# Segment sum: preparing one-hots for a group's further tiles ahead of the matmul, and pacing the expert-weight loads

A Trainium2 kernel in raw Bass, reviewed for correctness before it was run.

## The reference

~~~python
import numpy as np
import jax
import jax.numpy as jnp
def _softmax(x, axis=-1):
    return jax.nn.softmax(x, axis=axis)
def _gelu(x):
    return jax.nn.gelu(x, approximate=True)
def _silu(x):
    return jax.nn.silu(x)
def _sigmoid(x):
    return jax.nn.sigmoid(x)
def _layernorm(x, axis=-1, eps=1e-05):
    m = jnp.mean(x, axis=axis, keepdims=True)
    v = jnp.var(x, axis=axis, keepdims=True)
    return (x - m) / jnp.sqrt(v + eps)
def _scatter_add(tgt, idx, src, axis=0):
    return tgt.at[idx].add(src)
def _segment_sum(src, seg, n):
    return jax.ops.segment_sum(src, seg, n)
kernel_name = 'mk_gnn_ffn_d2_gnn_r32_798d24'
def setup_inputs(seed: int=0):
    np.random.seed(seed)
    _w = jnp.asarray
    def _rec_inputs():
        import jax
        import jax.numpy as jnp
        _gk = jax.random.key(seed)
        x = -0.0002117 + 1 * jax.random.normal(jax.random.fold_in(_gk, 1), (3125, 256), jnp.float32)
        _s = jax.random.randint(jax.random.fold_in(_gk, 2), (25000,), 0, 3125, jnp.int32)
        _d = jax.random.randint(jax.random.fold_in(_gk, 3), (25000,), 0, 3125, jnp.int32)
        _loop = jnp.arange(3125, dtype=jnp.int32)
        src = jnp.concatenate([_s, _d, _loop])
        dst = jnp.concatenate([_d, _s, _loop])
        _o = jnp.argsort(dst, stable=True)
        src = src[_o]
        dst = dst[_o]
        edge_type_20 = jax.random.randint(jax.random.fold_in(_gk, 12), (53125,), 0, 20, jnp.int32)
        edge_weight1 = jax.random.uniform(jax.random.fold_in(_gk, 13), (53125, 1), jnp.float32, 0.0, 0.999998)
        return (x, src, dst, edge_type_20, edge_weight1)
    x, src, dst, edge_type_20, edge_weight1 = _rec_inputs()
    def _L0_gnn_setup():
        import jax, jax.numpy as jnp
        import numpy as np
        N_NODES = 3125
        N_EDGES = 100000
        D_IN = 256
        D_OUT = 256
        key = jax.random.key(seed)
        k1, k2, k3, k4 = jax.random.split(key, 4)
        x = jax.random.normal(k1, (N_NODES, D_IN), dtype=jnp.float32)
        edge_row = jax.random.randint(k2, (N_EDGES,), 0, N_NODES, dtype=jnp.int32)
        edge_col = jax.random.randint(k3, (N_EDGES,), 0, N_NODES, dtype=jnp.int32)
        bound = float(np.sqrt(6.0 / D_IN))
        weight = jax.random.uniform(k4, (D_IN, D_OUT), dtype=jnp.float32, minval=-bound, maxval=bound)
        bias = jnp.zeros((D_OUT,), dtype=jnp.float32)
        return {'x': x, 'edge_row': edge_row, 'edge_col': edge_col, 'weight': weight, 'bias': bias}
    _L0_gnn_all = _L0_gnn_setup()
    _L0_gnn_in = {k: v for k, v in _L0_gnn_all.items() if k in ('weight', 'bias')}
    del _L0_gnn_all
    def _L0_ffn_setup():
        import math
        import jax, jax.numpy as jnp
        import numpy as np
        CAPACITY_FACTOR = 1.25
        TOP_K = 2
        LN_EPS = 1e-05
        def _layer_norm(x, gamma, beta):
            mu = jnp.mean(x, axis=-1, keepdims=True)
            var = jnp.var(x, axis=-1, keepdims=True)
            return (x - mu) * jax.lax.rsqrt(var + LN_EPS) * gamma + beta
        key = jax.random.key(seed)
        ks = jax.random.split(key, 4)
        B, S, D, F, E = (8, 128, 256, 512, 8)
        x = jax.random.normal(ks[0], (B, S, D), dtype=jnp.float32)
        Wr = jax.random.normal(ks[1], (D, E), dtype=jnp.float32) / np.sqrt(D)
        br = jnp.zeros((E,), jnp.float32)
        W1 = jax.random.normal(ks[2], (E, D, F), dtype=jnp.float32) / np.sqrt(D)
        b1 = jnp.zeros((E, F), jnp.float32)
        W2 = jax.random.normal(ks[3], (E, F, D), dtype=jnp.float32) / np.sqrt(F)
        b2 = jnp.zeros((E, D), jnp.float32)
        gamma = jnp.ones((D,), jnp.float32)
        beta = jnp.zeros((D,), jnp.float32)
        return {'x': x, 'Wr': Wr, 'br': br, 'W1': W1, 'b1': b1, 'W2': W2, 'b2': b2, 'gamma': gamma, 'beta': beta}
    _L0_ffn_all = _L0_ffn_setup()
    _L0_ffn_in = {k: v for k, v in _L0_ffn_all.items() if k in ('Wr', 'br', 'W1', 'b1', 'W2', 'b2', 'gamma', 'beta')}
    del _L0_ffn_all
    def _L1_gnn_setup():
        import jax, jax.numpy as jnp
        import numpy as np
        N_NODES = 10000
        N_EDGES = 10000
        NUM_RELS = 20
        IN_FEAT = 256
        OUT_FEAT = 256
        key = jax.random.key(seed)
        k1, k2, k3, k4, k5, k6 = jax.random.split(key, 6)
        h = jax.random.normal(k1, (N_NODES, IN_FEAT), dtype=jnp.float32)
        gain = float(np.sqrt(2.0))
        limit = gain * float(np.sqrt(6.0 / (IN_FEAT + OUT_FEAT)))
        weight = jax.random.uniform(k2, (NUM_RELS, IN_FEAT, OUT_FEAT), dtype=jnp.float32, minval=-limit, maxval=limit)
        norm = jax.random.uniform(k3, (N_EDGES, 1), dtype=jnp.float32)
        edge_src = jax.random.randint(k4, (N_EDGES,), 0, N_NODES, dtype=jnp.int32)
        edge_dst = jax.random.randint(k5, (N_EDGES,), 0, N_NODES, dtype=jnp.int32)
        rel_type = jax.random.randint(k6, (N_EDGES,), 0, NUM_RELS, dtype=jnp.int32)
        return {'h': h, 'weight': weight, 'norm': norm, 'edge_src': edge_src, 'edge_dst': edge_dst, 'rel_type': rel_type}
    _L1_gnn_all = _L1_gnn_setup()
    _L1_gnn_in = {k: v for k, v in _L1_gnn_all.items() if k in ('weight',)}
    del _L1_gnn_all
    def _L1_ffn_setup():
        import jax, jax.numpy as jnp
        import numpy as np
        C = 256
        HID = 1024
        E = 8
        TEMP = 1.0
        key = jax.random.key(seed)
        ks = jax.random.split(key, 7)
        x = jax.random.normal(ks[0], (8, 512, C), dtype=jnp.float32)
        W1 = jax.random.normal(ks[1], (C, HID), dtype=jnp.float32) * 0.02
        b1 = jnp.zeros((HID,), dtype=jnp.float32)
        Wg = jax.random.normal(ks[2], (HID, E), dtype=jnp.float32) * 0.02
        bg = jnp.zeros((E,), dtype=jnp.float32)
        Wd = jax.random.normal(ks[3], (E, HID, C), dtype=jnp.float32) * 0.02
        bd = jnp.zeros((E, C), dtype=jnp.float32)
        return {'x': x, 'W1': W1, 'b1': b1, 'Wg': Wg, 'bg': bg, 'Wd': Wd, 'bd': bd}
    _L1_ffn_all = _L1_ffn_setup()
    _L1_ffn_in = {k: v for k, v in _L1_ffn_all.items() if k in ('W1', 'b1', 'Wg', 'bg', 'Wd', 'bd')}
    del _L1_ffn_all
    return {'x': x, 'src': src, 'dst': dst, 'edge_type_20': edge_type_20, 'edge_weight1': edge_weight1, 'L0_gnn_weight': _L0_gnn_in['weight'], 'L0_gnn_bias': _L0_gnn_in['bias'], 'L0_ffn_Wr': _L0_ffn_in['Wr'], 'L0_ffn_br': _L0_ffn_in['br'], 'L0_ffn_W1': _L0_ffn_in['W1'], 'L0_ffn_b1': _L0_ffn_in['b1'], 'L0_ffn_W2': _L0_ffn_in['W2'], 'L0_ffn_b2': _L0_ffn_in['b2'], 'L0_ffn_gamma': _L0_ffn_in['gamma'], 'L0_ffn_beta': _L0_ffn_in['beta'], 'L1_gnn_weight': _L1_gnn_in['weight'], 'L1_ffn_W1': _L1_ffn_in['W1'], 'L1_ffn_b1': _L1_ffn_in['b1'], 'L1_ffn_Wg': _L1_ffn_in['Wg'], 'L1_ffn_bg': _L1_ffn_in['bg'], 'L1_ffn_Wd': _L1_ffn_in['Wd'], 'L1_ffn_bd': _L1_ffn_in['bd']}
def reference(x, src, dst, edge_type_20, edge_weight1, L0_gnn_weight, L0_gnn_bias, L0_ffn_Wr, L0_ffn_br, L0_ffn_W1, L0_ffn_b1, L0_ffn_W2, L0_ffn_b2, L0_ffn_gamma, L0_ffn_beta, L1_gnn_weight, L1_ffn_W1, L1_ffn_b1, L1_ffn_Wg, L1_ffn_bg, L1_ffn_Wd, L1_ffn_bd):
    import jax
    import jax.numpy as jnp
    def _L0_gnn_ref(x, edge_row, edge_col, weight, bias):
        import jax, jax.numpy as jnp
        import numpy as np
        N_NODES = 3125
        N_EDGES = 100000
        D_IN = 256
        D_OUT = 256
        support = x @ weight
        gathered = jnp.take(support, edge_col, axis=0)
        out = jax.ops.segment_sum(gathered, edge_row, num_segments=N_NODES)
        return out + bias
    def _L0_ffn_ref(x, Wr, br, W1, b1, W2, b2, gamma, beta):
        import math
        import jax, jax.numpy as jnp
        import numpy as np
        CAPACITY_FACTOR = 1.25
        TOP_K = 2
        LN_EPS = 1e-05
        def _layer_norm(x, gamma, beta):
            mu = jnp.mean(x, axis=-1, keepdims=True)
            var = jnp.var(x, axis=-1, keepdims=True)
            return (x - mu) * jax.lax.rsqrt(var + LN_EPS) * gamma + beta
        B, S, D = x.shape
        E = Wr.shape[1]
        N = B * S
        K = TOP_K
        logits = jnp.mean(x, axis=1) @ Wr + br
        routing_weights = jax.nn.softmax(logits, axis=-1)
        capacity = float(math.ceil(N * CAPACITY_FACTOR / E))
        expected_loads = routing_weights.sum(axis=0) * (N / B)
        scale = jnp.where(expected_loads > capacity, capacity / expected_loads, 1.0)
        routing_weights = jax.nn.softmax(routing_weights * scale, axis=-1)
        rw_tok = jnp.broadcast_to(routing_weights[:, None, :], (B, S, E)).reshape(N, E)
        top_w, top_i = jax.lax.top_k(rw_tok, K)
        top_w = jax.nn.softmax(top_w, axis=-1)
        xf = x.reshape(N, D)
        h = jax.nn.gelu(jnp.einsum('nd,edf->enf', xf, W1) + b1[:, None, :], approximate=False)
        y = jnp.einsum('enf,efd->end', h, W2) + b2[:, None, :]
        w_dense = jnp.zeros((N, E), x.dtype).at[jnp.arange(N)[:, None], top_i].add(top_w)
        out = jnp.einsum('ne,end->nd', w_dense, y).reshape(B, S, D)
        out = _layer_norm(out + x, gamma, beta)
        return out
    def _L1_gnn_ref(h, weight, norm, edge_src, edge_dst, rel_type):
        import jax, jax.numpy as jnp
        import numpy as np
        N_NODES = 10000
        N_EDGES = 10000
        NUM_RELS = 20
        IN_FEAT = 256
        OUT_FEAT = 256
        h_all = jnp.einsum('ni,rio->nro', h, weight)
        msg = h_all[edge_src, rel_type] * norm
        agg = jax.ops.segment_sum(msg, edge_dst, num_segments=h.shape[0])
        return jax.nn.relu(agg)
    def _L1_ffn_ref(x, W1, b1, Wg, bg, Wd, bd):
        import jax, jax.numpy as jnp
        import numpy as np
        C = 256
        HID = 1024
        E = 8
        TEMP = 1.0
        orig_shape = x.shape
        xf = x.reshape(-1, orig_shape[-1])
        H = jax.nn.gelu(xf @ W1 + b1, approximate=False)
        probs = jax.nn.softmax((H @ Wg + bg) / TEMP, axis=-1)
        assign = jnp.argmax(probs, axis=-1)
        out = jnp.zeros_like(xf)
        for e in range(Wd.shape[0]):
            y = H @ Wd[e] + bd[e]
            sel = (assign == e)[:, None]
            out = out + jnp.where(sel, probs[:, e:e + 1] * y, 0.0)
        return out.reshape(orig_shape)
    x = x + _L0_gnn_ref(_layernorm(x, axis=-1), src, dst, L0_gnn_weight, L0_gnn_bias)
    x = x + _L0_ffn_ref(_layernorm(x, axis=-1)[None], L0_ffn_Wr, L0_ffn_br, L0_ffn_W1, L0_ffn_b1, L0_ffn_W2, L0_ffn_b2, L0_ffn_gamma, L0_ffn_beta)[0]
    x = x + _L1_gnn_ref(_layernorm(x, axis=-1), L1_gnn_weight, edge_weight1, src, dst, edge_type_20)
    x = x + _L1_ffn_ref(_layernorm(x, axis=-1)[None], L1_ffn_W1, L1_ffn_b1, L1_ffn_Wg, L1_ffn_bg, L1_ffn_Wd, L1_ffn_bd)[0]
    return x
_drawn_inputs = setup_inputs
def setup_inputs(seed=0):
    import zlib
    import numpy as np
    out = dict(_drawn_inputs(seed))
    spreads = {'L0_gnn_bias': (0.0, 0.46),
     'L0_ffn_br': (0.0, 0.1),
     'L0_ffn_b1': (0.0, 0.8),
     'L0_ffn_b2': (0.0, 0.8),
     'L0_ffn_gamma': (1.0, 0.2),
     'L0_ffn_beta': (0.0, 0.53),
     'L1_ffn_b1': (0.0, 0.8),
     'L1_ffn_bg': (0.0, 0.8),
     'L1_ffn_bd': (0.0, 0.8)}
    factors = {'L0_ffn_Wr': 8.0, 'L1_ffn_W1': 8.0, 'L1_ffn_Wg': 8.0, 'L1_ffn_Wd': 8.0}
    for name, (base, spread) in spreads.items():
        noise = np.random.default_rng([zlib.crc32(name.encode()), seed]).standard_normal(out[name].shape)
        drawn = base * np.exp(spread * noise) if base else spread * noise
        out[name] = jnp.asarray(drawn.astype(out[name].dtype))
    for name, factor in factors.items():
        out[name] = (out[name] * factor).astype(out[name].dtype)
    return out
~~~

## The kernel before

This version passed the check below.

Parts that the change does not touch are left out, as marked.

~~~python
from contextlib import ExitStack
import concourse.bass as bass
from concourse import mybir
F32 = mybir.dt.float32
F32R = mybir.dt.float32r
I32 = mybir.dt.int32
ALU = mybir.AluOpType
ACT = mybir.ActivationFunctionType
AX = mybir.AxisListType
P = 128
N = 3125
D = 256
KD = D // P
NT = -(-N // P)
LAST = N - (NT - 1) * P
U = 5
IT = NT // U
NP = NT * P
E = 53125
CH = 4
GE = CH * P
NG = -(-E // GE)
ELAST = E - (NG - 1) * GE
RING = 4
R = 20
RP = R // 2
NE = 8
F0, F1 = 512, 1024
K0, K1 = F0 // P, F1 // P
ST = (N - NE) // P + NE
SC = 4
EPS = 1e-5
CAP = float(-(-N * 5 // (4 * NE)))
assert NT == U * IT and NG % RING == 0 and ST % (2 * SC) == 0
def build(nc, x, src, dst, rel, ew, wg, bias, wr, br, w1, b1, w2, b2, gamma, beta,
          wrel, v1, c1, vg, cg, wd, bd, out):
    ctx = ExitStack()
    def sb(name, shape, dt=F32):
        return ctx.enter_context(nc.sbuf_tensor(name, shape, dt))
    def sem(name):
        return ctx.enter_context(nc.semaphore(name))
    def ds(i, n):
        return bass.ds(i, n)
    def scratch(part):
        def run():
            with ExitStack() as own:
                part(lambda name, shape, dt=F32: own.enter_context(nc.sbuf_tensor(name, shape, dt)))
        return run
    support_d = nc.dram_tensor("support_d", (N, D), F32).ap()
    rel_d = nc.dram_tensor("rel_d", (N, R * D), F32).ap()
    rel_rows = rel_d.rearrange("n (r d) -> (n r) d", r=R)
    sorted_d = nc.dram_tensor("sorted_d", (ST * P, D), F32).ap()
    y_d = nc.dram_tensor("y_d", (ST * P, D), F32).ap()
# ... lines 54 to 61 left out
    iota_row = sb("iota_row", [P, P])
    tile_base = sb("tile_base", [P, NT])
    iota_i = sb("iota_i", [P, P], I32)
    base_i = sb("base_i", [P, NT], I32)
# ... lines 66 to 81 left out
    srcrel_i = sb("srcrel_i", [P, CH, NG], I32)
    dst_f = sb("dst_f", [P, CH, NG])
    dst_rel = sb("dst_rel", [P, CH, NG + 1])
    ew_f = sb("ew_f", [P, CH, NG])
    idx_slot = sb("idx_slot", [P, RING, CH], I32)
    spans = sb("spans", [1, 3, NG + 1], I32)
    bank = [ctx.enter_context(nc.psum_tensor(f"bank{i}", [P, 512], F32)) for i in range(8)]
    def tslot(u):
        return bank[u][:, 0:D]
    s_wd, s_v1, s_bd = sem("wd_loaded"), sem("v1_loaded"), sem("bd_loaded")
    s_zero = sem("sorted_d_zeroed")
# ... lines 93 to 108 left out
    def load_and_constants():
        s_x, s_small, s_const = sem("x_loaded"), sem("small_loaded"), sem("const_step")
        s_ci, s_pad = sem("iota_written"), sem("x_padding_zeroed")
        with nc.Block() as block:
# ... lines 113 to 142 left out
            def _(dve):
                nc.vector.memset(x_all[:, NT - 1, :], 0.0).then_inc(s_pad, 1)
                dve.wait_ge(s_ci, 2)
                nc.vector.tensor_copy(iota_row[:, :], iota_i[:, :])
                nc.vector.tensor_copy(tile_base[:, :], base_i[:, :])
    @scratch
    def edges(own):
        raw = own("raw", [P, 3, GE], I32)
        ef = own("ef", [P, 4, GE])
        SRC, SRCREL, DST, EW = range(4)
        lim = own("lim", [P, 2])
        cmpr = own("cmpr", [P, 2, NT - 1])
        tiles = own("tiles", [P, 3])
        first_row = own("first_row", [1, NG])
        s_pad, s_in, s_step = sem("edge_padding"), sem("edges_loaded"), sem("edge_step")
        s_f, s_t, s_tab, s_ev = sem("edge_rows_ready"), sem("edges_transposed"), sem("spans_summed"), sem("edge_copies")
        with nc.Block() as block:
# ... lines 160 to 172 left out
            def _(dve):
# ... lines 174 to 185 left out
                for m in range(2):
                    link(nc.vector.tensor_scalar(cmpr[0:NG, m, :], tile_base[0:NG, 1:NT], lim[0:NG, m:m + 1], None,
                                                 ALU.is_le))
                link(nc.vector.tensor_reduce(tiles[0:NG, 0:2], cmpr[0:NG, :, :], AX.X, ALU.add))
                nc.vector.tensor_tensor(tiles[0:NG, 2:3], tiles[0:NG, 1:2], tiles[0:NG, 0:1], ALU.subtract)\
                    .then_inc(s_f, 1)
                dve.wait_ge(s_t, 4)
                nc.vector.tensor_copy(src_i[:, :, :].rearrange("p j g -> p (j g)"), bank[SRC][:, 0:CH * NG])
                nc.vector.tensor_copy(srcrel_i[:, :, :].rearrange("p j g -> p (j g)"), bank[SRCREL][:, 0:CH * NG])
                nc.vector.tensor_copy(dst_f[:, :, :].rearrange("p j g -> p (j g)"), bank[DST][:, 0:CH * NG])\
                    .then_inc(s_ev, 1)
                nc.vector.memset(dst_rel[:, :, NG:NG + 1], 0.0)
                nc.vector.tensor_copy(ew_f[:, :, :].rearrange("p j g -> p (j g)"), bank[EW][:, 0:CH * NG])
                dve.wait_ge(s_tab, 1)
                nc.vector.tensor_copy(spans[:, :, 0:NG], bank[4][0:1, 0:3 * NG].rearrange("a (k g) -> a k g", k=3))
                nc.vector.memset(spans[:, :, NG:NG + 1], 0)
                nc.vector.tensor_scalar(first_row[:, :], bank[4][0:1, NG:2 * NG], -float(P), None, ALU.mult)\
                    .then_inc(s_ev, 1)
                dve.wait_ge(s_tab, 2)
                dve.wait_ge(s_ev, 2)
                nc.vector.tensor_tensor(dst_rel[:, :, 0:NG], dst_f[:, :, :],
                                        bank[5][:, None, 0:NG].to_broadcast([P, CH, NG]), ALU.add)
            @block.tensor
            def _(pe):
# ... lines 210 to 215 left out
                pe.wait_ge(s_f, 2)
                nc.tensor.matmul(bank[4][0:1, 0:NG], tiles[0:NG, 2:3], before[0:NG, 0:NG], start=True, stop=True)
                nc.tensor.matmul(bank[4][0:1, NG:2 * NG], tiles[0:NG, 0:1], ident[0:NG, 0:NG], start=True, stop=True)
                nc.tensor.matmul(bank[4][0:1, 2 * NG:3 * NG], tiles[0:NG, 2:3], ident[0:NG, 0:NG],
                                 start=True, stop=True).then_inc(s_tab, 1)
                pe.wait_ge(s_ev, 2)
                nc.tensor.matmul(bank[5][:, 0:NG], ones[0:1, :], first_row[:, :], start=True, stop=True)\
                    .then_inc(s_tab, 1)
    def join_stats(link, st, m, v, t):
        link(nc.vector.tensor_tensor(m, st[:, :, 1], st[:, :, 4], ALU.add))
        link(nc.vector.tensor_tensor(t, st[:, :, 1], st[:, :, 4], ALU.subtract))
        link(nc.vector.tensor_scalar(m, m, 0.5, None, ALU.mult))
        link(nc.vector.tensor_tensor(t, t, t, ALU.mult))
# ... lines 229 to 231 left out
    def row_stats(dve, tag):
# ... lines 233 to 242 left out
        link(nc.vector.tensor_tensor(rstd[:, NT - 1:NT], rstd[:, NT - 1:NT], valid[:, :], ALU.mult))
    def normalise(to, of, w):
        return nc.vector.tensor_scalar(to, of[:, ds(w, 1), :].rearrange("p a d -> p (a d)"), mean[:, ds(w, 1)], rstd[:, ds(w, 1)],
                                       ALU.subtract, ALU.mult)
    def three_products(to, terms):
        for i, (ah, al, bh, bl) in enumerate(terms):
            nc.tensor.matmul(to, ah, bh, start=(i == 0), stop=False)
            nc.tensor.matmul(to, ah, bl, start=False, stop=False)
            last = nc.tensor.matmul(to, al, bh, start=False, stop=(i == len(terms) - 1))
        return last
    def transposes(u, b=None):
        for k in range(KD):
            last = nc.tensor.transpose(tslot(u if b is None else b)[:, k * P:(k + 1) * P], xn[:, u, k * P:(k + 1) * P], ident[:, :])
        return last
    @scratch
    def support(own):
# ... lines 259 to 308 left out
                with pe.Fori(1, IT) as it:
                    one_pass(it, False)
            @block.scalar
            def _(act):
                def one_pass(it, first):
                    for u in range(U):
                        w = it * U + u
                        act.wait_ge(s_T, w + 1)
                        if not first:
                            act.wait_ge(s_mm, w - U + 1)
                        nc.scalar.copy(xT[:, u, :, :].rearrange("p k n -> p (k n)"), tslot(u % 3)).then_inc(s_xT, 1)
                one_pass(0, True)
                with act.Fori(1, IT) as it:
                    one_pass(it, False)
            @block.sync
            def _(sp):
                with sp.Fori(0, IT - 1) as it:
                    for u in range(U):
                        w = it * U + u
                        sp.wait_ge(s_row, w + 1)
                        sp.dma_start(support_d[ds(w * P, P), :], rows[:, u, :]).then_inc(s_out[u], 16)
                for u in range(U):
                    w = (IT - 1) * U + u
                    n = min(P, N - w * P)
                    sp.wait_ge(s_row, w + 1)
                    sp.dma_start(support_d[w * P:w * P + n, :], rows[0:n, u, :]).then_inc(s_out[u], 16)
                for u in range(U):
                    sp.wait_ge(s_out[u], 16 * IT)
    def segment_sum(tag, table, index, weighted, acc, fresh, meanwhile):
        with ExitStack() as mine:
            def own(name, shape, dt=F32):
                return mine.enter_context(nc.sbuf_tensor(f"{tag}_{name}", shape, dt))
            segment_sum_program(own, tag, table, index, weighted, acc, fresh, meanwhile)
    def segment_sum_program(own, tag, table, index, weighted, acc, fresh, meanwhile):
        head = own("head", [P, RING, CH, D], F32R)
        rest = own("rest", [P, 2, CH, D], F32R)
        onehot = own("onehot", [P, 3, CH, P], F32R)
        dst_rel2 = own("dst_rel2", [P, CH])
        s_idx, s_got = sem(f"{tag}_indices_ready"), [sem(f"{tag}_rows_gathered{s}") for s in range(RING)]
        s_go = sem(f"{tag}_gathers_started")
        s_head, s_rest = sem(f"{tag}_heads_ready"), sem(f"{tag}_rests_ready")
        s_hot = sem(f"{tag}_onehot_ready")
        s_sum, s_acc, s_used = sem(f"{tag}_summed"), sem(f"{tag}_added"), sem(f"{tag}_group_used")
        s_rel2, s_hot2 = sem(f"{tag}_further_dst_rel"), sem(f"{tag}_further_onehot")
        s_sum2, s_acc2 = sem(f"{tag}_further_summed"), sem(f"{tag}_further_added")
        passes, LAP = NG // (2 * RING), 2 * RING
        def column(of, g):
            return of[:, :, ds(g, 1)].rearrange("p j a -> p (j a)")
        with nc.Block() as block:
            @block.sync
            def _(sp):
                meanwhile(sp)
            @block.scalar
            def _(act):
                def indices(g, s):
                    nc.scalar.copy(idx_slot[:, s, :], column(index, g)).then_inc(s_idx, 1)
                def group(it, s, first, last):
                    g = it * LAP + s
                    act.wait_ge(s_got[s % RING], 16 * CH * (2 * it + s // RING + 1))
                    if not first or s >= RING:
                        act.wait_ge(s_used, g - RING + 1)
                    for j in range(CH):
                        ins = nc.scalar.activation(head[:, s % RING, j, :], ring[:, s % RING, j, :], ACT.Copy,
                                                   scale=ew_f[:, j, ds(g, 1)] if weighted else 1.0)
                    ins.then_inc(s_head, 1)
                    if not (last and s > LAP - RING) and not (first and s == 0):
                        act.wait_ge(s_rest, g)
                        indices(g + RING - 1, (s + RING - 1) % RING)
                for s in range(RING):
                    indices(s, s)
                for s in range(LAP):
                    group(0, s, True, False)
                with act.Fori(1, passes - 1) as it:
                    for s in range(LAP):
                        group(it, s, False, False)
                for s in range(LAP):
                    group(passes - 1, s, False, True)
            @block.gpsimd
            def _(pool):
                with pool.Fori(0, passes) as it:
                    for s in range(LAP):
                        pool.wait_ge(s_idx, it * LAP + s + 1)
                        pool.sem_inc(s_go, 1)
                        for j in range(CH):
                            nc.gpsimd.indirect_dma_start(
                                out=ring[:, s % RING, j, :], out_offset=None, in_=table,
                                in_offset=bass.IndirectOffsetOnAxis(ap=idx_slot[:, s % RING, j:j + 1], axis=0),
                            ).then_inc(s_got[s % RING], 16)
            @block.vector
            def _(dve):
                def make_onehot(slot, rel_of):
                    for j in range(CH):
                        last = nc.vector.tensor_scalar(onehot[:, slot, j, :], iota_row[:, :], rel_of(j), None,
                                                       ALU.is_equal)
                    return last
                def first_onehot(g, s):
                    make_onehot(s % 2, lambda j: dst_rel[:, j, ds(g, 1)]).then_inc(s_hot, 1)
                def add(w, b):
                    return nc.vector.tensor_tensor(acc[:, ds(w, 1), :], acc[:, ds(w, 1), :],
                                                   bank[b][:, None, 0:D], ALU.add)
                def split(it, s):
                    g = it * LAP + s
                    dve.wait_ge(s_head, g + 1)
                    if weighted:
                        for j in range(CH):
                            last = nc.vector.scalar_tensor_tensor(
                                out=rest[:, s % 2, j, :], in0=ring[:, s % RING, j, :], scalar=ew_f[:, j, ds(g, 1)],
                                in1=head[:, s % RING, j, :].bitcast(F32), op0=ALU.mult, op1=ALU.subtract)
                    else:
                        last = nc.vector.tensor_tensor(rest[:, s % 2, :, :], ring[:, s % RING, :, :],
                                                       head[:, s % RING, :, :].bitcast(F32), ALU.subtract)
                    last.then_inc(s_rest, 1)
                def finish(g, b):
                    w = dve.value_load(spans[0:1, 1, ds(g, 1)], min_val=0, max_val=NT - 1)
                    further = dve.value_load(spans[0:1, 2, ds(g, 1)], min_val=0, max_val=NT - 1)
                    dve.wait_ge(s_sum, g + 1)
                    dve.wait_ge(s_acc, g + 1)
                    add(w, b).then_inc(s_acc, 1)
                    with dve.If(further > 0):
                        before_g = dve.value_load(spans[0:1, 0, ds(g, 1)], min_val=0, max_val=NG * NT)
                        with dve.Fori(0, further) as i:
                            v = nc.s_assert_within(w + i + 1, 1, NT - 1, skip_runtime_bounds_check_because=
                                                   "a group's tiles end at that of its greatest destination")
                            n = before_g + i + 1
                            nc.vector.tensor_scalar(dst_rel2[:, :], column(dst_f, g), tile_base[:, ds(v, 1)], None,
                                                    ALU.subtract).then_inc(s_rel2, 1)
                            dve.wait_ge(s_rel2, n)
                            make_onehot(2, lambda j: dst_rel2[:, j:j + 1]).then_inc(s_hot2, 1)
                            dve.wait_ge(s_sum2, n)
                            add(v, 2).then_inc(s_acc2, 1)
                            dve.wait_ge(s_acc2, n)
                        nc.vector.nop()
                    nc.vector.nop().then_inc(s_used, 1)
                def step(it, s, first):
                    g = it * LAP + s
                    split(it, s)
                    if not first:
                        finish(g - 1, (s - 1) % 2)
                    first_onehot(g + 1, s + 1)
                if fresh:
                    nc.vector.memset(acc[:, :, :], 0.0).then_inc(s_acc, 1)
                else:
                    dve.sem_inc(s_acc, 1)
                first_onehot(0, 0)
                for s in range(LAP):
                    step(0, s, s == 0)
                with dve.Fori(1, passes) as it:
                    for s in range(LAP):
                        step(it, s, False)
                finish(NG - 1, (NG - 1) % 2)
            @block.tensor
            def _(pe):
                def product(slot, s, b):
                    for j in range(CH):
                        for i, part in enumerate((head[:, s % RING, j, :], rest[:, s % 2, j, :])):
                            last = nc.tensor.matmul(bank[b][:, 0:D], onehot[:, slot, j, :], part,
                                                    start=(j == i == 0), stop=(j == CH - 1 and i == 1))
                    return last
                with pe.Fori(0, passes) as it:
                    for s in range(LAP):
                        g = it * LAP + s
                        further = pe.value_load(spans[0:1, 2, ds(g, 1)], min_val=0, max_val=NT - 1)
                        pe.wait_ge(s_hot, g + 1)
                        pe.wait_ge(s_rest, g + 1)
                        product(s % 2, s, s % 2).then_inc(s_sum, 1)
                        with pe.If(further > 0):
                            before_g = pe.value_load(spans[0:1, 0, ds(g, 1)], min_val=0, max_val=NG * NT)
                            with pe.Fori(0, further) as i:
                                pe.wait_ge(s_hot2, before_g + i + 1)
                                product(2, s, 2).then_inc(s_sum2, 1)
                            pe.nop()
                        pe.nop()
    def transposed_norm(tag, summed=False, weights=None):
        xTh, xTl = late["xTh"], late["xTl"]
        s_xn, s_T = sem(f"{tag}_xn_ready"), sem(f"{tag}_transposed")
        s_xT, s_xTl = sem(f"{tag}_head_ready"), sem(f"{tag}_rest_ready")
        s_wh = sem(f"{tag}_weight_heads")
        with nc.Block() as block:
            @block.vector
            def _(dve):
                row_stats(dve, tag)
                def one_pass(it, first):
                    for u in range(U):
                        w = it * U + u
                        if not first:
                            dve.wait_ge(s_T, w - U + 1)
                        normalise(xn[:, u, :], x_all, w).then_inc(s_xn, 1)
                    for u in range(U):
                        w = it * U + u
                        dve.wait_ge(s_xT, w + 1)
                        nc.vector.tensor_tensor(xTl[:, :, ds(w * P, P)], tslot(u).rearrange("p (k n) -> p k n", k=KD),
                                                xTh[:, :, ds(w * P, P)].bitcast(F32), ALU.subtract).then_inc(s_xTl, 1)
                one_pass(0, True)
                with dve.Fori(1, IT) as it:
                    one_pass(it, False)
            @block.tensor
            def _(pe):
                def one_pass(it, first, last_pass):
                    for u in range(U):
                        w = it * U + u
                        pe.wait_ge(s_xn, w + 1)
                        if not first:
                            pe.wait_ge(s_xTl, w - U + 1)
                        if summed:
                            nc.tensor.matmul(bank[U][0:1, 0:D], ones[:, 0:1], xn[:, u, :], start=(first and u == 0),
                                             stop=(last_pass and u == U - 1), skip_group_check=True)
                        transposes(u).then_inc(s_T, 1)
                one_pass(0, True, False)
                with pe.Fori(1, IT - 1) as it:
                    one_pass(it, False, False)
                one_pass(IT - 1, False, True)
            @block.scalar
            def _(act):
                with act.Fori(0, IT) as it:
                    for u in range(U):
                        w = it * U + u
                        act.wait_ge(s_T, w + 1)
                        nc.scalar.copy(xTh[:, :, ds(w * P, P)], tslot(u).rearrange("p (k n) -> p k n", k=KD))\
                            .then_inc(s_xT, 1)
            if weights:
                @block.sync
# ... lines 530 to 532 left out
                def _(pool):
# ... lines 534 to 536 left out
                    nc.gpsimd.tensor_tensor(late["v1_l"][:, :, :], late["v1_raw"], late["v1_h"][:, :, :].bitcast(F32),
                                            ALU.subtract)
    idx2 = sb("idx2", [1, 2], I32)
    w_pair = sb("w_pair", [P, 2])
    @scratch
    def routing(own):
# ... lines 543 to 555 left out
        with nc.Block() as block:
            @block.vector
            def _(dve):
                link = Chain(dve, s_step)
                def row(i):
                    return rt[0:1, i, :]
                def s(i):
                    return sc[0:1, i:i + 1]
                nc.vector.tensor_copy(row_sum[:, :], bank[U][0:1, 0:D]).then_inc(s_sum, 1)
                dve.wait_ge(s_col, 1)
# ... lines 566 to 569 left out
                def softmax(n):
                    link(nc.vector.tensor_reduce(s(0), row(0), AX.X, ALU.max))
                    nc.vector.tensor_scalar(row(0), row(0), s(0), None, ALU.subtract).then_inc(s_exp, 1)
                    dve.wait_ge(s_e, n)
                    link(nc.vector.tensor_reduce(s(1), row(1), AX.X, ALU.add))
# ... lines 575 to 594 left out
                nc.vector.tensor_copy(idx2[:, :], sc[0:1, 6:8]).then_inc(s_idx, 1)
                nc.vector.tensor_scalar(sc[0:1, 8:10], sc[0:1, 4:6], s(4), None, ALU.subtract).then_inc(s_exp, 1)
                dve.wait_ge(s_e, 3)
                link(nc.vector.tensor_reduce(s(0), sc[0:1, 10:12], AX.X, ALU.add))
# ... lines 599 to 613 left out
                dve.wait_ge(s_w1h, 1)
                nc.vector.tensor_tensor(w1_l[:, :, :, :], w1_raw, w1_h[:, :, :, :].bitcast(F32), ALU.subtract)
                dve.wait_ge(s_w2h, 1)
                nc.vector.tensor_tensor(w2_l[:, :, :, :], w2_raw, w2_h[:, :, :, :].bitcast(F32), ALU.subtract)
            @block.scalar
            def _(act):
# ... lines 620 to 647 left out
            def _(sp):
                sp.wait_ge(s_idx, 1)
                for i in range(2):
                    e = sp.value_load(idx2[0:1, i:i + 1], min_val=0, max_val=NE - 1)
                    sp.dma_start(w1_raw[:, i, :, :], w1[ds(e, 1), :, :].rearrange("a (k p) n -> p (a k) n", p=P))\
                        .then_inc(s_ld, 16)
# ... lines 654 to 660 left out
    def top2_ffn(own):
        HW = U * P // 2
# ... lines 663 to 672 left out
        NH = 2 * 2 * K0
        with nc.Block() as block:
# ... lines 675 to 717 left out
            def _(pool):
                with pool.Fori(0, IT) as c:
                    for i in range(NH):
# ... lines 721 to 723 left out
                        nc.gpsimd.tensor_tensor(hl[:, f, part], gelu[:, i % 4, :], hh[:, f, part].bitcast(F32),
                                                ALU.subtract).then_inc(s_hl, 1)
            @block.vector
            def _(dve):
                STEPS = 28
                with dve.Fori(0, IT) as c:
# ... lines 730 to 745 left out
                    for u in range(U):
                        last = nc.vector.tensor_scalar(o[:, u, :], o[:, u, :], mv[:, u:u + 1], rs[:, u:u + 1],
                                                       ALU.subtract, ALU.mult)
                    link(last)
                    link(nc.vector.tensor_tensor(o[:, :, :], o[:, :, :], gamma_s[:, None, :].to_broadcast([P, U, D]),
# ... lines 751 to 757 left out
    def relational_table(own):
        xTh, xTl = late["xTh"], late["xTl"]
        STAGES, BANKS = 10, 5
# ... lines 761 to 767 left out
        TURN = 2 * NT
        assert TURN % STAGES == 0 and TURN % BANKS == 0 and STAGES * 2 * D == K1 * U * P
        def copied(it, m):
            return it * (TURN // 2) + m // 2 + 1
        with nc.Block() as block:
            @block.sync
# ... lines 774 to 786 left out
            def _(pool):
# ... lines 788 to 794 left out
                for q in range(RP):
# ... lines 796 to 802 left out
                    nc.gpsimd.tensor_tensor(wl[:, i, :, :], raw[:, i, :, :, :].rearrange("p k r d -> p k (r d)"),
                                            wh[:, i, :, :].bitcast(F32), ALU.subtract).then_inc(s_w, 1)
                    if q + 2 < RP:
                        pool.wait_ge(s_w, q + 1)
# ... lines 807 to 861 left out
    def choose_logits():
        s_h, s_g, s_l, s_c = sem("p4_hidden_product"), sem("p4_gelu_done"), sem("p4_logits"), sem("p4_logits_copied")
        NH = K1 * 2
        with nc.Block() as block:
            @block.tensor
            def _(pe):
                xTh, xTl = late["xTh"], late["xTl"]
                def chunk(c, first):
                    def tokens(k, h):
                        cols = ds(c * (U * P) + h * HW1, HW1)
                        return xTh[:, k, cols], xTl[:, k, cols]
                    hidden_products(pe, c, first, s_h, s_g, tokens, HW1, 2)
                    pe.wait_ge(s_g, (c + 1) * NH)
# ... lines 875 to 905 left out
    def dispatch(own):
# ... lines 907 to 919 left out
        ALLE = [P, NT, NE]
        with nc.Block() as block:
            @block.vector
            def _(dve):
                link = Chain(dve, s_step)
                link(nc.vector.tensor_reduce(vec[:, :], logit[:, :, :], AX.X, ALU.max))
                nc.vector.tensor_tensor(work[:, :, :], logit[:, :, :], vec[:, :, None].to_broadcast(ALLE),
                                        ALU.subtract).then_inc(s_max, 1)
                dve.wait_ge(s_exp, 1)
                link(nc.vector.tensor_reduce(vec[:, :], sel[:, :, :], AX.X, ALU.add))
# ... lines 930 to 953 left out
                link(nc.vector.tensor_tensor(cnt[:, :, :], inc[:, NT - 1, :, None].to_broadcast([P, NE, NT]),
                                             tile_base[:, None, :].to_broadcast([P, NE, NT]), ALU.is_gt))
                link(nc.vector.tensor_reduce(base[:, :], cnt[:, :, :], AX.X, ALU.add))
                link(nc.vector.tensor_copy(nt[0][:, :], base[:, :]))
# ... lines 958 to 963 left out
                upto = nt[b]
                link(nc.vector.tensor_tensor(base[:, :], upto[:, :], base[:, :], ALU.subtract))
                link(nc.vector.tensor_scalar(base[:, :], base[:, :], float(P), None, ALU.mult))
                link(nc.vector.tensor_tensor(work[:, :, :], inc[:, :, :], tot[:, :, :], ALU.subtract))
                link(nc.vector.tensor_tensor(work[:, :, :], work[:, :, :],
                                             bank[0][:, 0:NT * NE].rearrange("p (t e) -> p t e", t=NT), ALU.add))
# ... lines 970 to 977 left out
                for w in range(NT):
# ... lines 979 to 981 left out
                    nc.vector.tensor_scalar(xn[:, u, :], x_all[:, w, :], mean[:, w:w + 1], rstd[:, w:w + 1],
                                            ALU.subtract, ALU.mult).then_inc(s_xn, 1)
            @block.scalar
            def _(act):
# ... lines 986 to 1006 left out
    def sorted_experts(own):
        W = SC * P
        CN = ST // SC
# ... lines 1010 to 1020 left out
        with nc.Block() as block:
# ... lines 1022 to 1033 left out
            def _(pe):
# ... lines 1035 to 1043 left out
                def hidden(c, i, first):
                    pe.wait_ge(s_xT, (c + 1) * SC)
                    hidden_products(pe, c, first, s_h, s_g, lambda k, h: (xTh[:, i, k, :], xTl[:, i, k, :]), W, 1)
                def outputs(c, first):
                    pe.wait_ge(s_g, (c + 1) * K1)
                    for u in range(SC):
                        e = pe.value_load(expert_i[0:1, ds(c * SC + u, 1)], min_val=0, max_val=NE - 1)
                        if not first or u >= 2:
                            pe.wait_ge(s_r, c * SC + u - 1)
# ... lines 1053 to 1085 left out
            def _(dve):
                dve.wait_ge(s_bd, 16)
                def split(c, i, first):
                    for u in range(SC):
# ... lines 1090 to 1096 left out
                        nc.vector.tensor_tensor(xTl[:, i, :, part], rows, xTh[:, i, :, part].bitcast(F32),
                                                ALU.subtract).then_inc(s_xT, 1)
                def finish(c, first):
                    for u in range(SC):
                        e = dve.value_load(expert_i[0:1, ds(c * SC + u, 1)], min_val=0, max_val=NE - 1)
                        dve.wait_ge(s_y, c * SC + u + 1)
                        if not first:
# ... lines 1104 to 1130 left out
                        pool.wait_ge(s_add, w - U + 1)
                    nc.gpsimd.indirect_dma_start(
                        out=xn[0:n, w % U, :], out_offset=None, in_=y_d,
                        in_offset=bass.IndirectOffsetOnAxis(ap=pos_i[0:n, w:w + 1], axis=0)).then_inc(s_got[w % U], 16)
            @block.vector
            def _(dve):
                for w in range(NT):
                    n = P if w < NT - 1 else LAST
                    dve.wait_ge(s_got[w % U], 16 * (w // U + 1))
                    nc.vector.scalar_tensor_tensor(
                        out=x_all[0:n, w, :], in0=xn[0:n, w % U, :], scalar=prob[0:n, w:w + 1],
                        in1=x_all[0:n, w, :], op0=ALU.mult, op1=ALU.add).then_inc(s_add, 1)
            @block.sync
            def _(sp):
                for c in range(IT):
                    sp.wait_ge(s_add, (c + 1) * U)
                    if c < IT - 1:
                        sp.dma_start(out[c * U * P:(c + 1) * U * P, :].rearrange("(t p) d -> p t d", p=P),
                                     x_all[:, c * U:(c + 1) * U, :]).then_inc(s_out, 16)
                sp.dma_start(out[c * U * P:(NT - 1) * P, :].rearrange("(t p) d -> p t d", p=P),
                             x_all[:, c * U:NT - 1, :]).then_inc(s_out, 16)
                sp.dma_start(out[(NT - 1) * P:N, :], x_all[0:LAST, NT - 1, :]).then_inc(s_out, 16)
                sp.wait_ge(s_out, 16 * (IT + 1))
    valid = sb("valid", [P, 1])
    ZERO_DMAS = 4
    def prefetch():
        zeros = hT[:, 0:4, :].rearrange("p a b -> p (a b)")[:, 0:ST * D // ZERO_DMAS]
        s_z = sem("zeros_ready")
        with nc.Block() as block:
            @block.vector
            def _(dve):
                nc.vector.memset(zeros, 0.0).then_inc(s_z, 1)
                nc.vector.tensor_scalar(valid[:, :], before[:, LAST:LAST + 1], 1.0, None, ALU.mult)
            @block.scalar
            def _(act):
                act.wait_ge(s_z, 1)
                rows = sorted_d.rearrange("(p r) d -> p (r d)", p=P)
                n = ST * D // ZERO_DMAS
                for i in range(ZERO_DMAS):
                    act.dma_start(rows[:, i * n:(i + 1) * n], zeros).then_inc(s_zero, 16)
                act.wait_ge(s_zero, 16 * ZERO_DMAS)
    live, count = [], [0]
    def allocate(*buffers):
        def run():
            live.append(ExitStack())
            for name, shape, dt in buffers:
                count[0] += 1
                late[name] = live[-1].enter_context(nc.sbuf_tensor(f"{name}_{count[0]}", shape, dt))
        return run
    def release():
        live.pop().close()
    def nothing(sp):
        pass
    def load_expert_weights(sp):
        for e in range(NE):
            sp.dma_start(late["wd_s"][:, e * K1 * D:(e + 1) * K1 * D].rearrange("p (k d) -> p k d", k=K1),
                         wd[e, :, :].rearrange("(k p) d -> p k d", p=P)).then_inc(s_wd, 16)
    late["v1_raw"] = pool_of[:, 0:KD * F1].rearrange("p (k n) -> p k n", k=KD)
    transposed = (("xTh", [P, KD, NP], F32R), ("xTl", [P, KD, NP], F32R))
    parts = [
        load_and_constants, edges, prefetch, support,
        lambda: segment_sum("sum1", support_d, src_i, False, x_all, False, nothing),
        allocate(*transposed),
        lambda: transposed_norm("ln2", summed=True),
        allocate(("w1_h", [P, 2, KD, F0], F32R), ("w1_l", [P, 2, KD, F0], F32R), ("w2_h", [P, 2, K0, D], F32R),
                 ("w2_l", [P, 2, K0, D], F32R), ("b1_s", [P, 2, K0], F32), ("b2c", [P, D], F32)),
        routing, top2_ffn,
        release,
        lambda: transposed_norm("ln3"),
        relational_table,
        release,
        allocate(("wd_s", [P, NE * K1 * D], F32)),
        allocate(("agg", [P, NT, D], F32)),
        lambda: segment_sum("sum3", rel_rows, srcrel_i, True, late["agg"], True, load_expert_weights),
        add_relu,
        release,
        allocate(("v1_h", [P, KD, F1], F32R), ("v1_l", [P, KD, F1], F32R)),
        allocate(*transposed),
        lambda: transposed_norm("ln4", weights=True), choose_logits,
        release,
        dispatch, sorted_experts, combine,
        release, release,
    ]
    with ctx:
        for part in parts:
            part()
INS = ["x", "src", "dst", "edge_type_20", "edge_weight1", "L0_gnn_weight", "L0_gnn_bias", "L0_ffn_Wr", "L0_ffn_br",
       "L0_ffn_W1", "L0_ffn_b1", "L0_ffn_W2", "L0_ffn_b2", "L0_ffn_gamma", "L0_ffn_beta", "L1_gnn_weight",
       "L1_ffn_W1", "L1_ffn_b1", "L1_ffn_Wg", "L1_ffn_bg", "L1_ffn_Wd", "L1_ffn_bd"]
def kernel(**inputs):
    import numpy as np
    import concourse.bacc as bacc
    from concourse.bass_utils import run_bass_kernel_spmd
    nc = bacc.Bacc("TRN2", target_bir_lowering=False, num_devices=1)
    arrays, args = {}, []
    for name in INS:
        a = np.ascontiguousarray(inputs[name])
        arrays[f"in_{name}"] = a
        args.append(nc.dram_tensor(f"in_{name}", a.shape, mybir.dt.from_np(a.dtype), kind="ExternalInput").ap())
    out = nc.dram_tensor("out", (N, D), F32, kind="ExternalOutput").ap()
    build(nc, *args, out)
    r = run_bass_kernel_spmd(nc, [arrays], core_ids=[0])
    return r.results[0]["out"]
~~~

## The change

A group of 512 sorted edges may reach past its first destination tile, and TensorE then waits for VectorE to build a second one-hot. The change builds the first such one-hot at the top of the group's step, before the split, so that TensorE can go from the main product straight into the further one. `s_sum2` and `s_acc2` start at 1, so that one count expresses "the previous product" or "the previous add" is done, and TensorE itself waits on `s_acc2` before it reuses bank 2. The expert-weight loads are also paced by `s_head`, so that they interleave with the gathers.

~~~diff
--- before.py
+++ after.py
@@ -356,9 +356,9 @@
             return of[:, :, ds(g, 1)].rearrange("p j a -> p (j a)")
         with nc.Block() as block:
             @block.sync
             def _(sp):
-                meanwhile(sp)
+                meanwhile(sp, s_head)
             @block.scalar
             def _(act):
                 def indices(g, s):
                     nc.scalar.copy(idx_slot[:, s, :], column(index, g)).then_inc(s_idx, 1)
@@ -417,8 +417,24 @@
                     else:
                         last = nc.vector.tensor_tensor(rest[:, s % 2, :, :], ring[:, s % RING, :, :],
                                                        head[:, s % RING, :, :].bitcast(F32), ALU.subtract)
                     last.then_inc(s_rest, 1)
+                def further_onehot(g, w, i, n):
+                    v = nc.s_assert_within(w + i + 1, 1, NT - 1, skip_runtime_bounds_check_because=
+                                           "a group's tiles end at that of its greatest destination")
+                    nc.vector.tensor_scalar(dst_rel2[:, :], column(dst_f, g), tile_base[:, ds(v, 1)], None,
+                                            ALU.subtract).then_inc(s_rel2, 1)
+                    dve.wait_ge(s_rel2, n)
+                    make_onehot(2, lambda j: dst_rel2[:, j:j + 1]).then_inc(s_hot2, 1)
+                    return v
+                def prepare_further(g):
+                    further = dve.value_load(spans[0:1, 2, ds(g, 1)], min_val=0, max_val=NT - 1)
+                    with dve.If(further > 0):
+                        w = dve.value_load(spans[0:1, 1, ds(g, 1)], min_val=0, max_val=NT - 1)
+                        before_g = dve.value_load(spans[0:1, 0, ds(g, 1)], min_val=0, max_val=NG * NT)
+                        dve.wait_ge(s_sum2, before_g + 1)
+                        further_onehot(g, w, 0, before_g + 1)
+                        nc.vector.nop()
                 def finish(g, b):
                     w = dve.value_load(spans[0:1, 1, ds(g, 1)], min_val=0, max_val=NT - 1)
                     further = dve.value_load(spans[0:1, 2, ds(g, 1)], min_val=0, max_val=NT - 1)
                     dve.wait_ge(s_sum, g + 1)
@@ -426,31 +442,33 @@
                     add(w, b).then_inc(s_acc, 1)
                     with dve.If(further > 0):
                         before_g = dve.value_load(spans[0:1, 0, ds(g, 1)], min_val=0, max_val=NG * NT)
                         with dve.Fori(0, further) as i:
+                            n = before_g + i + 1
                             v = nc.s_assert_within(w + i + 1, 1, NT - 1, skip_runtime_bounds_check_because=
                                                    "a group's tiles end at that of its greatest destination")
-                            n = before_g + i + 1
-                            nc.vector.tensor_scalar(dst_rel2[:, :], column(dst_f, g), tile_base[:, ds(v, 1)], None,
-                                                    ALU.subtract).then_inc(s_rel2, 1)
-                            dve.wait_ge(s_rel2, n)
-                            make_onehot(2, lambda j: dst_rel2[:, j:j + 1]).then_inc(s_hot2, 1)
-                            dve.wait_ge(s_sum2, n)
+                            dve.wait_ge(s_sum2, n + 1)
+                            dve.wait_ge(s_acc2, n)
                             add(v, 2).then_inc(s_acc2, 1)
-                            dve.wait_ge(s_acc2, n)
+                            with dve.If(further > i + 1):
+                                further_onehot(g, w, i + 1, n + 1)
+                                nc.vector.nop()
                         nc.vector.nop()
                     nc.vector.nop().then_inc(s_used, 1)
                 def step(it, s, first):
                     g = it * LAP + s
+                    prepare_further(g)
                     split(it, s)
                     if not first:
                         finish(g - 1, (s - 1) % 2)
                     first_onehot(g + 1, s + 1)
+                first_onehot(0, 0)
                 if fresh:
                     nc.vector.memset(acc[:, :, :], 0.0).then_inc(s_acc, 1)
                 else:
                     dve.sem_inc(s_acc, 1)
-                first_onehot(0, 0)
+                dve.sem_inc(s_sum2, 1)
+                dve.sem_inc(s_acc2, 1)
                 for s in range(LAP):
                     step(0, s, s == 0)
                 with dve.Fori(1, passes) as it:
                     for s in range(LAP):
@@ -474,8 +492,9 @@
                         with pe.If(further > 0):
                             before_g = pe.value_load(spans[0:1, 0, ds(g, 1)], min_val=0, max_val=NG * NT)
                             with pe.Fori(0, further) as i:
                                 pe.wait_ge(s_hot2, before_g + i + 1)
+                                pe.wait_ge(s_acc2, before_g + i + 1)
                                 product(2, s, 2).then_inc(s_sum2, 1)
                             pe.nop()
                         pe.nop()
     def transposed_norm(tag, summed=False, weights=None):
@@ -1178,12 +1197,13 @@
                 late[name] = live[-1].enter_context(nc.sbuf_tensor(f"{name}_{count[0]}", shape, dt))
         return run
     def release():
         live.pop().close()
-    def nothing(sp):
+    def nothing(sp, s_head):
         pass
-    def load_expert_weights(sp):
+    def load_expert_weights(sp, s_head):
         for e in range(NE):
+            sp.wait_ge(s_head, 8 * (e + 1))
             sp.dma_start(late["wd_s"][:, e * K1 * D:(e + 1) * K1 * D].rearrange("p (k d) -> p k d", k=K1),
                          wd[e, :, :].rearrange("(k p) d -> p k d", p=P)).then_inc(s_wd, 16)
     late["v1_raw"] = pool_of[:, 0:KD * F1].rearrange("p (k n) -> p k n", k=KD)
     transposed = (("xTh", [P, KD, NP], F32R), ("xTl", [P, KD, NP], F32R))
~~~

## The check

The check is the build for the chip, then a run in the instruction-level simulator with its race detector on. The run must end, and the outputs must be finite and agree with the reference within bounds. The ways it can end:

A. it passes
B. a data race: two accesses to the same memory (SBUF, PSUM or DRAM) that nothing orders, a PSUM bank conflict among them
C. a semaphore race: a wait that different increments can meet, or an increment or clear that is not ordered with a wait and can change what the wait sees
D. deadlock or hang: instructions wait on each other for ever, whether the build finds the cycle, the simulator stops, or the run times out
E. NaN or inf turns up in an output or on the way
F. wrong values: finite, but they differ from the reference by more than the check allows
G. a read of memory that was never written or still holds another tile's data, or an access out of bounds
H. the build refuses the kernel: no space, an operand or instruction that the hardware rules do not allow, or a check of the builder such as low-precision accumulation
I. the chip stops the program with an error

## The review, before the run

Sizes: NG = 104 groups, 13 passes of 8. There are about 17 edges per node, so a group covers about 30 nodes and a tile takes about 2176 edges. `further` is therefore 0 for most groups and 1 for the group that crosses a tile boundary, first at about group 4. Let n be the running number of a further product, from 1.

**Checked and found safe**
- `onehot` slot 2 and `dst_rel2`: `prepare_further` waits `s_sum2 >= before_g + 1`. With the initial 1, every earlier further product has finished, so the old one-hot and its scalars have been consumed. The `i + 1` case waits `s_sum2 >= n + 1` first.
- `dst_rel2` write then read: `dve.wait_ge(s_rel2, n)` remains.
- Bank 2: TensorE's `pe.wait_ge(s_acc2, before_g + i + 1)` means n-1 further adds have drained it. VectorE reads it after `s_sum2 >= n + 1`.
- Banks 0 and 1: unchanged; `first_onehot(g + 1)` still follows `finish(g - 1)`.
- `s_used`: the nop still follows the waits on `s_sum` and on the last `s_sum2`, so `head` is not overwritten early.
- Initial increments: VectorE's `sem_inc` on both semaphores precedes the one-hot that lets TensorE make its first `s_sum2` increment. No wait can be met by the wrong one.
- `load_expert_weights`: the largest wait is 64 and `s_head` reaches 104. Both callbacks take the new argument.
- Column NG of `dst_rel` exists for `first_onehot(104)`. The range asserted for `v` is the old one.

**Deadlock**
`prepare_further(g)` runs before `finish(g - 1)`. If group g-1 had `further` = 2 and group g had any, VectorE would wait for a product whose one-hot it builds only later. These inputs never have `further` = 2. With 1 in both groups, product g-1 needs only the one-hot from step g-1 and earlier adds, so it proceeds. This is a latent hang that the data does not reach.

**Least trusted: `acc` after the last further add**
The old loop ran `add(v, 2).then_inc(s_acc2, 1)` and then `dve.wait_ge(s_acc2, n)`, so the add had completed before anything else used that tile. The new loop waits `s_acc2 >= n` before the add. With the initial 1, that covers add n-1 only. Nothing on VectorE waits for n+1 in that group when `further` is 1.

Take group 4: w = 0, v = 1, n = 1. `finish(4)` issues `add(1, 2)`. Group 5 starts in tile 1, so `finish(5)` issues `add(1, 1)`, which reads and writes the same `acc[:, 1, :]`. The waits between them are:
- `s_acc >= 6`, met by group 4's main add, which was issued before the further add;
- `s_sum >= 6`, met by product 5, which needs `first_onehot(5)` and `split(5)`, both earlier on VectorE than `finish(4)`'s further add;
- `s_head >= 7` in `split(6)`, whose ScalarE chain needs `s_used >= 3` and `s_rest` up to 5, also earlier;
- TensorE's wait on `s_acc2 >= 2`, which comes only at the next further product, groups later.

No path carries completion of `add(1, 2)` to `add(1, 1)`. Other VectorE instructions stand between them, so the values would probably be right. The Trainium skill (DVE perf modes page) says that the drain between operations does not make a same-engine read-after-write safe, although one intervening operation removed the stale read in its measurement.

A detector that goes by semaphores will not count that distance. The old code points the same way: `dve.wait_ge(s_acc, g + 1)` orders main adds that are already separated by one-hots and a split. The moved wait orders further adds of different tiles, which never overlap.

**Numerics**: the products and the order of additions are unchanged.

**Build**: `dve.If(further > i + 1)` compares two runtime values inside nested control flow, a small risk.

Chances: A 0.22, B 0.66, C 0.03, D 0.04, E 0.00, F 0.01, G 0.01, H 0.03, I 0.00.
Forecast: B

## The result

The version failed with a data race.

~~~text
RaceCondition: Single-core race (core 0)
READ(x_all) without proper synchronization with prior op WRITE(x_all) which is DVE instruction #190, but this READ is only synchronized with DVE instructions through #189.
Prior Instruction I-1864 : DVE TensorTensor out=[dt.float32@x_all_set:R[DVE_tmp_1873][[6400, 128], [1, 256]]] in=[dt.float32@x_all_set:R[DVE_tmp_1873][[6400, 128], [1, 256]], dt.float32@bank2_set:[[512, 128], [1, 256]]] op=AluOpType.add  update:S[sum1_further_added]++1
Current Instruction I-1975 : DVE TensorTensor out=[dt.float32@x_all_set:R[DVE_tmp_1980][[6400, 128], [1, 256]]] in=[dt.float32@x_all_set:R[DVE_tmp_1980][[6400, 128], [1, 256]], dt.float32@bank1_set:[[512, 128], [1, 256]]] op=AluOpType.add  update:S[sum1_added]++1
~~~

## The repair

A later version passed the same check. Against the failing version:

~~~diff
--- before.py
+++ after.py
@@ -441,20 +441,20 @@
                     dve.wait_ge(s_acc, g + 1)
                     add(w, b).then_inc(s_acc, 1)
                     with dve.If(further > 0):
                         before_g = dve.value_load(spans[0:1, 0, ds(g, 1)], min_val=0, max_val=NG * NT)
                         with dve.Fori(0, further) as i:
                             n = before_g + i + 1
                             v = nc.s_assert_within(w + i + 1, 1, NT - 1, skip_runtime_bounds_check_because=
                                                    "a group's tiles end at that of its greatest destination")
                             dve.wait_ge(s_sum2, n + 1)
-                            dve.wait_ge(s_acc2, n)
                             add(v, 2).then_inc(s_acc2, 1)
+                            dve.wait_ge(s_acc2, n + 1)
                             with dve.If(further > i + 1):
                                 further_onehot(g, w, i + 1, n + 1)
                                 nc.vector.nop()
                         nc.vector.nop()
                     nc.vector.nop().then_inc(s_used, 1)
                 def step(it, s, first):
                     g = it * LAP + s
                     prepare_further(g)
                     split(it, s)
~~~

## Why

**The fault.** The failing version kept a wait on `s_acc2` with the same threshold, but moved it to the other side of the add and raised the count by one:

- Before: `add(v, 2).then_inc(s_acc2, 1)` was followed by `dve.wait_ge(s_acc2, n)`. The semaphore started at 0, so after n adds it held n. The wait meant that this add had finished.
- After: `dve.sem_inc(s_acc2, 1)` starts the count at 1, and `dve.wait_ge(s_acc2, n)` stands before the add. The values are 1 plus n-1 finished adds, so the wait now means only that the previous further add has finished.

Completion of add n is the value n + 1. VectorE waits for that only at the next further add. With `further` equal to 1, that comes in a later group, after other instructions have used the same tile of `acc`.

**The order of events.** Edges are sorted by destination. A group g that runs over into tile v ends in v, so the next group normally begins there. `finish(g)` issues the main add for tile w and then `add(v, 2)` from bank 2. `finish(g + 1)` issues a main add whose tile is v. It reads and writes the same columns of `acc`.

The waits in front of that second add do not cover the first:

- `dve.wait_ge(s_acc, g + 1)`, taken in `finish(g + 1)`, is met by group g's main add, which was issued before the further add.
- `dve.wait_ge(s_sum, g + 1)`, taken in `finish(g + 1)`, needs the main product of group g + 1. That product needs `first_onehot(g + 1)` and `split(g + 1)`, both earlier on VectorE than `finish(g)`.
- `split(g + 2)` waits on `s_head`. The ScalarE and gather chain behind it depends on `s_used` and `s_rest` values that are also older.
- TensorE's `pe.wait_ge(s_acc2, before_g + i + 1)` comes only at the next further product.

The message fits this. In `sum1`, `acc` is `x_all`. The prior write takes `bank2_set` and updates `sum1_further_added`; the reader takes `bank1_set` and updates `sum1_added`. The reader is therefore the main add of an odd group. "Only synchronized with DVE instructions through #189" fits a wait that reaches the main add just before #190, though the numbering rule is not printed.

**The repair.** The added line `dve.wait_ge(s_acc2, n + 1)` after the add is the cure. With the initial 1, the value n + 1 is reached only when add n is done, so no later VectorE instruction can touch `acc` before that. It restores the ordering of the version before the change. It is a real ordering, not a way of hiding the access.

The deleted `dve.wait_ge(s_acc2, n)` had become redundant: the initial increment gives 1, and each earlier further add now ends by waiting for the next value. Its removal does not cure anything.

The rest of the change, namely `prepare_further`, the starting increments, TensorE's new wait and the paced weight loads, stands in the version that passed and is not the cause.

**Not settled.** The message does not say which group raced. The run stopped there, so whether `sum3` would have raced in the same way was not seen, although it uses the same code. A group with `further` of 2 followed by one with `further` above 0 would still hang in `prepare_further`; that was not run.

## On a chip

Probably only the checker objects here: the four `tensor_scalar` operations of a one-hot and the subtraction in `split` run on VectorE between the two adds. The Trainium skill (VectorE: DVE Perf Modes) says that the drain alone does not make a same-engine read-after-write safe, but that one intervening DVE operation removed the stale read where it was measured. That is a measurement and not a guarantee, and this kernel was not run on a chip.

## The review in hindsight

The forecast was right, and it named the pair that the tool reported: the further add from bank 2, then the next group's main add from bank 1, on the same tile.

The deciding step was to turn the moved wait into a count: "With the initial 1, that covers add n-1 only." The review then followed the remaining waits, `s_acc`, `s_sum`, `s_head` and TensorE's `s_acc2`. The first three led back to VectorE instructions issued before the further add, and the last comes only at a later further product, so the suspicion could not be closed.

It also separated the checker's view from the likely values, which kept it from dismissing the gap because other operations lie between. Its group 4 and group 5 were an estimate from the mean number of edges per node. The message confirms the two banks and an odd reading group, but not the group number.

## What to carry to other kernels

When a semaphore is given a starting increment, or a wait moves to the other side of the instruction that increments it, write down again which completed instruction each threshold stands for. A wait placed after an update may also be ordering every later user of that buffer, so list those users before moving it. On the same engine, program order alone did not satisfy the race detector for this read after a write: check that some wait between the two can be met only after the earlier write has completed.
